# A change to a kernel

A Trainium2 kernel in raw Bass. Each change is traced through the code before it is run; then its result is given, and at the end why.

## The inputs

From the reference program:

~~~python
kernel_name = 'mk_sandwich_d2_jaxref_r4_8460d9'
~~~

The reference program's inputs, by name, type and shape:

~~~text
L0_attn_tokens: float32 [2, 1024, 512]
L0_attn_Wqg: float32 [512, 3072]
L0_attn_Wkv: float32 [512, 3072]
L0_attn_Wo: float32 [2048, 512]
L0_attn_ls_iaw: float32 [16]
L0_attn_ls_hws: float32 [16]
L0_ffn_gate_up_packed: int32 [2816, 64]
L0_ffn_gate_up_scales: float16 [4, 2816]
L0_ffn_down_packed: int32 [512, 176]
L0_ffn_down_scales: float16 [11, 512]
L1_attn_Wq: float32 [512, 512]
L1_attn_Wk: float32 [128, 512]
L1_attn_Wv: float32 [128, 512]
L1_attn_Wo: float32 [512, 512]
L1_ffn_gate_w: float32 [1408, 512]
L1_ffn_up_w: float32 [1408, 512]
L1_ffn_down_w: float32 [512, 1408]
L1_ffn_gate_s: float32 [1408]
L1_ffn_up_s: float32 [1408]
L1_ffn_down_s: float32 [512]
~~~

## The kernel

This version passes the check below. Parts that the changes do not touch are left out, as marked.

~~~python
import math
from collections import namedtuple
from contextlib import ExitStack
import concourse.bass as bass
from concourse import mybir
F32 = mybir.dt.float32
F32R = mybir.dt.float32r
BF16 = mybir.dt.bfloat16
F16 = mybir.dt.float16
I32 = mybir.dt.int32
ALU = mybir.AluOpType
ACT = mybir.ActivationFunctionType
AX = mybir.AxisListType
P = 128
B, N, D = 2, 1024, 512
NT = N // P
KD = D // P
H0, DK, DV = 16, 64, 128
HW = DK + DV
INTER = 1408
KI = INTER // P
G1, GS1, HD1 = 8, 4, 16
C1 = D + 2 * G1 * HD1
LN_EPS, RMS_EPS, NORM_EPS = 1e-5, 1e-6, 1e-12
RSQRT_MAGIC = float(0x5F3759DF)
OTHER = 27 * N
PAIRS = ((0, 0), (0, 1), (1, 0))
def place(t):
    return (t + NT // 2) % NT
class Stage:
    def __init__(self, nc, name):
        self.nc, self.name, self.ctx, self.sems = nc, name, ExitStack(), []
    def __enter__(self):
        return self
# ... lines 35 to 41 stand in the diff
                if i + 1 == len(numbers) or numbers[i + 1] != n + 1:
                    self.nc.sync.sem_clear(range(first, n + 1))
            self.nc.all_engine_barrier()
        return self.ctx.__exit__(*e)
    def part(self, name):
        p = Stage(self.nc, name)
        p.ctx, p.sems = self.ctx, self.sems
        return p
    def sb(self, name, shape, dt=F32):
        return self.ctx.enter_context(self.nc.sbuf_tensor(f"{self.name}_{name}", shape, dt))
    def ps(self, name, shape=(P, 512), dt=F32):
        return self.ctx.enter_context(self.nc.psum_tensor(f"{self.name}_{name}", list(shape), dt))
    def sem(self, name):
        s = self.ctx.enter_context(self.nc.semaphore(f"{self.name}_{name}"))
        self.sems.append(s)
        return s
class Region:
    def __init__(self, nc, base, tag, lo=0):
        self.nc, self.base, self.tag, self.at = nc, base, tag, lo
    def sb(self, name, shape, dt=F32):
        t = self.nc.alloc_sbuf_tensor_at(f"{self.tag}_{name}", shape, dt, offset=self.base + 4 * self.at)
        self.at += math.prod(shape[1:]) * {F32: 4, F32R: 4, I32: 4, F16: 2}[dt] // 4
        return t
class Extra:
    def sync(self, sp, t):
        pass
    def tensor(self, pe, t):
        pass
    def scalar(self, act, t):
        pass
    def vector(self, dve, t):
        pass
class Chain:
    def __init__(self, eng, sem):
        self.eng, self.sem, self.count, self.base = eng, sem, 0, 0
    def __call__(self, ins):
        self.mark(ins)
        self.settle()
    def mark(self, ins):
        ins.then_inc(self.sem, 1)
        self.count += 1
    def settle(self):
        self.eng.wait_ge(self.sem, self.base + self.count)
    def body(self, base):
        self.base, self.count = base, 0
def rsqrt(link, dve, y, x, tmp):
    link(dve.tensor_scalar(y.bitcast(I32), x.bitcast(I32), -0.5, RSQRT_MAGIC, ALU.mult, ALU.add))
    for _ in range(3):
        link(dve.scalar_tensor_tensor(out=tmp, in0=y, scalar=-0.5, in1=x, op0=ALU.mult, op1=ALU.mult))
        link(dve.tensor_tensor(tmp, tmp, y, ALU.mult))
        link(dve.scalar_tensor_tensor(out=y, in0=tmp, scalar=1.5, in1=y, op0=ALU.add, op1=ALU.mult))
RSQRT_LINKS = 10
_S2 = -(0.5 ** (1 / 3))
_S1 = (-_S2 / 2) ** (1 / 3)
_S0 = -((_S1 / 2) ** (1 / 3))
# ... lines 97 to 101 left out
        link(dve.scalar_tensor_tensor(out=tmp, in0=x, scalar=y, in1=y, op0=ALU.mult, op1=ALU.mult))
        link(dve.scalar_tensor_tensor(out=y, in0=tmp, scalar=-3 * scale * scale, in1=y, op0=ALU.add, op1=ALU.mult))
# ... lines 104 to 106 left out
def constants(nc, st, K):
    s_fill, s_ident, s_scal, s_e, s_fillm = (st.sem(n) for n in ("fill", "ident", "scal", "e", "fillm"))
    raw = st.sb("raw", [P, 2, H0])
    with nc.Block() as block:
        @block.sync
        def _(sp):
            for j, name in enumerate(("ls_iaw", "ls_hws")):
                sp.dma_start(raw[:, j, :], K[name].rearrange("(o h) -> o h", o=1).to_broadcast([P, H0])).then_inc(s_scal, 16)
        @block.gpsimd
        def _(pool):
            pool.memset(K["ident"][:], 0.0).then_inc(s_fill, 1)
            pool.wait_ge(s_fill, 1)
# ... lines 119 to 131 left out
        def _(dve):
# ... lines 133 to 136 left out
            link = Chain(dve, s_fill)
# ... lines 138 to 141 left out
class EnterTokens:
    SLOTS = 6
    def __init__(self, st, mem, tr_ps, K, x_in, prefetch=()):
        self.K, self.x_in, self.prefetch, self.tr_ps = K, x_in, prefetch, tr_ps
        self.x = [mem.sb(f"x{i}", [P, D]) for i in range(self.SLOTS)]
# ... lines 147 to 149 left out
        self.s_load = [st.sem(f"load{t}") for t in range(NT)]
        self.s_stat, self.s_hat, self.s_tr, self.s_dve = st.sem("stat"), st.sem("hat"), st.sem("tr"), st.sem("dve")
        self.s_xt_hi, self.s_xt_lo, self.s_prefetch = st.sem("xt_hi"), st.sem("xt_lo"), st.sem("prefetch")
        self.links = 0
    def load(self, sp, t):
        if t >= self.SLOTS:
            sp.wait_ge(self.s_tr, t - self.SLOTS + 1)
        sp.dma_start(self.x[t % self.SLOTS][:], self.x_in(t)).then_inc(self.s_load[t], 16)
# ... lines 158 to 163 left out
    def moments(self, dve, half):
        link = Chain(dve, self.s_dve)
        link.body(self.links)
        tiles = range(half * NT // 2, (half + 1) * NT // 2)
        cols = slice(half * NT // 2, (half + 1) * NT // 2)
        for t in tiles:
            dve.wait_ge(self.s_load[t], 16)
            link.mark(dve.bn_stats(self.stats[:, t, :], self.x[t % self.SLOTS][:]))
        link.settle()
        dve.memset(self.spare[:], 0.0)
        for t in tiles:
# ... lines 175 to 182 left out
    def hat(self, act, t):
        act.wait_ge(self.s_stat, 2 * t // NT + 1)
        x = self.x[t % self.SLOTS]
        act.activation(x[:], x[:], ACT.Identity, bias=self.shift[:, t:t + 1], scale=self.rstd[:, t:t + 1]).then_inc(self.s_hat, 1)
    def transposes(self, pe, t):
# ... lines 188 to 190 left out
        for k in range(KD):
            tr = pe.transpose(self.tr_ps[t % 2][:, k * P:(k + 1) * P], self.x[t % self.SLOTS][:, k * P:(k + 1) * P], self.K["ident"][:])
        tr.then_inc(self.s_tr, 1)
    def xt_hi(self, act, t):
        act.wait_ge(self.s_tr, t + 1)
        act.activation(self.K["xT"][0][:, :, t * P:(t + 1) * P], self.tr_ps[t % 2][:].rearrange("p (k n) -> p k n", k=KD),
                       ACT.Copy).then_inc(self.s_xt_hi, 1)
    def xt_lo(self, dve, t):
        xT, dst = self.K["xT"], slice(t * P, (t + 1) * P)
        dve.wait_ge(self.s_xt_hi, t + 1)
        dve.tensor_tensor(xT[1][:, :, dst], self.tr_ps[t % 2][:].rearrange("p (k n) -> p k n", k=KD),
                          xT[0][:, :, dst].bitcast(F32), ALU.subtract).then_inc(self.s_xt_lo, 1)
# ... lines 203 to 235 left out
def finish_tokens(st, mem, K, x_in, x_out, *, kc, src, w, y_ps, tr_ps=None, norm="layer", y_scale=None, more=True, bufs=None, chunks=None,
# ... lines 237 to 240 left out
    else:
        chunks = ((0, (kc + 1) // 2), ((kc + 1) // 2, kc))
        lhs = [[[mem.sb(f"lhs{c}{part}", [P, chunks[c][1] - chunks[c][0], P], F32R) for part in range(2)]] for c in range(2)]
# ... lines 244 to 257 left out
    s_load, s_store = [st.sem("load0"), st.sem("load1")], [st.sem("store0"), st.sem("store1")]
    s_u, s_new, s_stat, s_hat, s_tr = st.sem("u"), st.sem("new"), st.sem("stat"), st.sem("hat"), st.sem("tr")
    s_lhs_hi, s_lhs_lo, s_mm = st.sem("lhs_hi"), st.sem("lhs_lo"), st.sem("mm")
    s_xt_hi, s_xt_lo, s_dve = st.sem("xt_hi"), st.sem("xt_lo"), st.sem("dve")
# ... lines 262 to 324 left out
    def split_hi(act, t, c):
# ... lines 326 to 329 left out
        act.activation(part_of(t, c)[0][:], source(t, c), ACT.Copy).then_inc(s_lhs_hi, 1)
    def scalar(act):
        def xt_hi(t):
            act.wait_ge(s_tr, t + 1)
            act.activation(xT[0][:, :, t * P:(t + 1) * P], tr_ps[t % 2][:].rearrange("p (k n) -> p k n", k=KD),
                           ACT.Copy).then_inc(s_xt_hi, 1)
# ... lines 336 to 367 left out
    def split_lo(dve, t, c):
        dve.wait_ge(s_lhs_hi, nth[t, c] + 1)
        dve.tensor_tensor(part_of(t, c)[1][:], source(t, c), part_of(t, c)[0][:].bitcast(F32), ALU.subtract).then_inc(s_lhs_lo, 1)
    def vector(dve):
        link = Chain(dve, s_dve)
        def xt_lo(t):
            dst = slice(t * P, (t + 1) * P)
            dve.wait_ge(s_xt_hi, t + 1)
            dve.tensor_tensor(xT[1][:, :, dst], tr_ps[t % 2][:].rearrange("p (k n) -> p k n", k=KD),
                              xT[0][:, :, dst].bitcast(F32), ALU.subtract).then_inc(s_xt_lo, 1)
# ... lines 378 to 456 left out
def layer0_heads(nc, st, mem, K, Wqg, Wkv, fill_ps, sim_ps, agg_ps, wo, out0):
    ident, ident_r, xT, scal, oT = K["ident"], K["ident_r"], K["xT"], K["scal"], K["oT"]
    HALF = NT // 2
# ... lines 460 to 484 left out
    s_wraw, s_whi, s_wlo = st.sem("wraw"), st.sem("whi"), st.sem("wlo")
    s_fill, s_free = st.sem("fill"), st.sem("free")
    s_sim, s_aff, s_attn, s_core = st.sem("sim"), st.sem("aff"), st.sem("attn"), st.sem("core")
    s_sq, s_sums, s_qks, s_vn = st.sem("sq"), st.sem("sums"), st.sem("qks"), st.sem("vn")
    s_th, s_silu, s_gate = st.sem("th"), st.sem("silu"), st.sem("gate")
    s_agg, s_asq, s_n, s_tn, s_o = st.sem("agg"), st.sem("asq"), st.sem("n"), st.sem("tn"), st.sem("o")
    s_hc, s_dve = st.sem("hc"), st.sem("dve")
# ... lines 492 to 503 left out
    def sync(sp):
# ... lines 505 to 512 left out
        sp.wait_ge(s_fill, fill_base(H0 - 2, True) + NT)
# ... lines 514 to 519 left out
    def tensor(pe):
        pe.sem_inc(s_core, 2)
        def project(n, j, base):
# ... lines 523 to 530 left out
            mm.then_inc(s_fill, 1)
        def transposes_qk(n, half, base, fs=(0, 1, 2)):
            pe.wait_ge(s_qks, 2 * n + half + 1)
            for f in fs:
# ... lines 535 to 538 left out
                tr.then_inc(s_fill, 1)
        def transposes_out(n, base):
            pe.wait_ge(s_o, n + 1)
            for f in range(2):
# ... lines 543 to 545 left out
                tr.then_inc(s_fill, 1)
        def similar(n, e, j):
# ... lines 548 to 550 left out
            for c in range(2):
                out, cols = sim_ps[j % 2][:, c * 512:(c + 1) * 512], slice(c * 512, (c + 1) * 512)
# ... lines 553 to 596 left out
    def transposes_last(pe):
        base = fill_base(H0 - 1, True) + OUT
        pe.wait_ge(s_o, H0)
        for f in range(2):
# ... lines 601 to 603 left out
            tr.then_inc(s_fill, 1)
    def scalar(act):
# ... lines 606 to 608 left out
        def weights_hi(n):
            act.wait_ge(s_wraw, 48 * n + 48)
            act.activation(w[0][:], (K["w_raw"] if isinstance(n, int) and n == 0 else w_raw)[:], ACT.Copy).then_inc(s_whi, 1)
        def read_projected(n, j, base):
            if j == 0 and not (isinstance(n, int) and n == 0):
                act.wait_ge(s_vn, n)
            act.wait_ge(s_fill, base + j + 1)
            act.activation(qkvg[:, j, :], fill_ps[j % 2][:, 0:W3], ACT.Copy).then_inc(s_free, 1)
# ... lines 617 to 621 left out
        def read_qk(e, half, base, fs=(0, 1, 2)):
            cols = slice(half * 512, (half + 1) * 512)
            for f in fs:
                dst = (q_hl[e], q_lh[e], k_hl)[f]
                act.wait_ge(s_fill, base + f + 1)
                act.activation(dst[:, cols], fill_ps[(half + f) % 2][:], ACT.Copy).then_inc(s_free, 1)
        def read_out(n, base):
            for f in range(2):
                act.wait_ge(s_fill, base + f + 1)
                act.activation(oT[:, f * HALF:(f + 1) * HALF, bass.ds(n, 1), :].rearrange("p t a n -> p t (a n)"),
                               fill_ps[f][:].rearrange("p (t n) -> p t n", t=HALF), ACT.Copy).then_inc(s_free, 1)
# ... lines 633 to 643 left out
        def sums_out(n):
            act.wait_ge(s_core, NT * n + NT + 2)
            act.activation(agg[:], agg_ps[:], ACT.Copy).then_inc(s_agg, 1)
# ... lines 647 to 722 left out
    def vector(dve):
        dve.sem_inc(s_attn, 2)
        dve.sem_inc(s_sums, 1)
        link = Chain(dve, s_dve)
        def weights_lo(n):
            dve.wait_ge(s_whi, n + 1)
            dve.tensor_tensor(w[1][:], (K["w_raw"] if isinstance(n, int) and n == 0 else w_raw)[:], w[0][:].bitcast(F32),
                              ALU.subtract).then_inc(s_wlo, 1)
# ... lines 731 to 741 left out
        def split_qk(n, half):
            tiles = slice(half * HALF, (half + 1) * HALF)
            link(dve.tensor_tensor(qkn[:], qkvg[:, tiles, 0:SV].rearrange("p t (a d) -> p t a d", a=2),
                                   rn[:, :, 0:2].unsqueeze(3).to_broadcast([P, HALF, 2, DK]), ALU.mult))
            link(dve.tensor_copy(qks[:, tiles, :, 0, :], qkn[:]))
            link(dve.tensor_tensor(qks[:, tiles, :, 1, :], qkn[:], qks[:, tiles, :, 0, :].bitcast(F32), ALU.subtract))
            dve.tensor_copy(qks[:, tiles, :, 2, :], qkn[:]).then_inc(s_qks, 1)
        def values(n, e, half):
            tiles = slice(half * HALF, (half + 1) * HALF)
            ins = dve.tensor_tensor(vn[e][:, tiles, :], qkvg[:, tiles, SV:SG],
                                    rn[:, :, 2:3].to_broadcast([P, HALF, DV]), ALU.mult)
# ... lines 753 to 771 left out
        def out_gate(n, e):
# ... lines 773 to 776 left out
            link(dve.tensor_tensor(gate[e][:], gate[e][:], e_rn[:].unsqueeze(2).to_broadcast([P, NT, DV]), ALU.mult))
# ... lines 778 to 841 left out
class SplitWeights:
    def __init__(self, st, w, src, kc, cols, bufs=4, mem=None):
        self.w, self.src, self.kc, self.BUFS = w, src, kc, bufs
        self.raw = [(mem or st).sb(f"wraw{i}", [P, cols]) for i in range(bufs)]
        self.s_raw = [st.sem(f"sw_raw{i}") for i in range(bufs)]
        self.s_hi, self.s_lo = st.sem("sw_hi"), st.sem("sw_lo")
# ... lines 848 to 854 left out
    def split_hi_one(self, act, k):
        act.wait_ge(self.s_raw[k % self.BUFS], 16 * (k // self.BUFS + 1))
        act.activation(self.w[0][:, k, :], self.raw[k % self.BUFS][:], ACT.Copy).then_inc(self.s_hi, 1)
# ... lines 858 to 860 left out
    def split_lo_one(self, dve, k):
        dve.wait_ge(self.s_hi, k + 1)
        dve.tensor_tensor(self.w[1][:, k, :], self.raw[k % self.BUFS][:], self.w[0][:, k, :].bitcast(F32),
                          ALU.subtract).then_inc(self.s_lo, 1)
# ... lines 865 to 869 left out
class Fp4Weights:
    def __init__(self, st, mem, gu_words, gu_scales, down_words, down_scales, shift):
# ... lines 872 to 880 left out
        self.s_const, self.const_count = st.sem("const"), 16
    def load_constants(self, sp):
        sp.dma_start(self.shift[:], self.shift_dram).then_inc(self.s_const, 16)
    def load_gu(self, sp, raw, s_raw, i):
        sp.dma_start(raw[:].rearrange("p k a o -> p (k a o)"), self.words["gu"][i].unsqueeze(1).to_broadcast([16, 8, KD * 2 * P])).then_inc(s_raw, 16)
        sp.dma_start(self.sc_gu[:], self.gu_scales[i].unsqueeze(0).to_broadcast([P, KD * 2 * P])).then_inc(s_raw, 16)
    def load_down(self, sp, raw, s_raw, i):
        sp.dma_start(raw[:], self.words["down"][i].unsqueeze(1).to_broadcast([16, 8, D])).then_inc(s_raw, 16)
        sp.dma_start(self.sc_down[:], self.down_scales[i].unsqueeze(0).to_broadcast([P, D])).then_inc(s_raw, 16)
# ... lines 890 to 903 left out
class PlainWeights:
    def __init__(self, st, gate_t, up_t, down_t, gate_s, up_s):
# ... lines 906 to 911 left out
        self.s_const, self.const_count = st.sem("const"), 32
# ... lines 913 to 920 left out
class GateUp:
    ITEMS = [(0, 0), (1, 0), (0, 1), (1, 1)] + [(i, c) for i in range(2, KI) for c in range(2)]
    def __init__(self, st, mem, K, W, gu_ps, hT, wd, x_ready=None, sil_mem=None, flip=0):
# ... lines 924 to 926 left out
        self.w = [[mem.sb(f"w{e}{part}", [P, KD, 2, P], F32R) for part in range(2)] for e in range(2)]
# ... lines 928 to 931 left out
        self.s_rawg, self.s_rawd, self.s_valg, self.s_vald = (st.sem(x) for x in ("rawg", "rawd", "valg", "vald"))
        self.s_hig, self.s_hid, self.s_log, self.s_lod = (st.sem(x) for x in ("hig", "hid", "log", "lod"))
        self.s_mm, self.s_sil, self.s_h, self.s_dve = (st.sem(x) for x in ("mm", "sil", "h", "dve"))
# ... lines 935 to 1023 left out
    def value(self, dve, raw, which, s_val):
        link = Chain(dve, self.s_dve)
        link.body(self.links)
        for before in ("gu", "down"):
# ... lines 1028 to 1032 left out
    def lo_gu(self, dve, i):
        dve.wait_ge(self.s_hig, i + 1)
        dve.tensor_tensor(self.w[i % 2][1][:], self.val_gu[:], self.w[i % 2][0][:].bitcast(F32), ALU.subtract).then_inc(self.s_log, 1)
        if self.fp4:
            dve.wait_ge(self.s_log, i + 1)
    def lo_down(self, dve, i):
# ... lines 1039 to 1044 left out
        dve.tensor_tensor(self.wd[1][:, i, :], self.val_down[:], self.wd[0][:, i, :].bitcast(F32), ALU.subtract).then_inc(self.s_lod, 1)
# ... lines 1046 to 1082 left out
class QkvProjection(Extra):
    def __init__(self, st, w_mem, raw_free, K, src, ps, qkv, x_ready):
# ... lines 1085 to 1087 left out
        self.w, self.xT, self.ps, self.qkv, self.x_ready = w, K["xT"], ps, qkv, x_ready
        self.s_mm, self.s_q, self.s_kv = st.sem("mm"), st.sem("q"), st.sem("kv")
# ... lines 1090 to 1101 left out
    def read_q(self, act, t):
        act.wait_ge(self.s_mm, 2 * t + 1)
        act.activation(self.qkv[:, place(t), 0:D], self.ps[t % 2][0][:], ACT.Copy).then_inc(self.s_q, 1)
    def read_kv(self, dve, t):
        dve.wait_ge(self.s_mm, 2 * t + 2)
        dve.tensor_copy(self.qkv[:, place(t), D:C1], self.ps[t % 2][1][:, 0:C1 - D]).then_inc(self.s_kv, 1)
# ... lines 1108 to 1117 left out
        if 1 <= t <= KD:
            self.weights.split_hi_one(act, t - 1)
        for i in self.AT.get(t, ()):
            self.read_q(act, i)
    def vector(self, dve, t):
        if 1 <= t <= KD:
            self.weights.split_lo_one(dve, t - 1)
        for i in self.AT.get(t, ()):
            if i < 4:
                self.read_kv(dve, i)
class GateUpAhead(Extra):
    def __init__(self, gu, first, second, free=None):
        self.gu, self.first, self.second, self.free = gu, first, second, free
    def sync(self, sp, t):
        if t == self.first - 2:
            if self.free:
                self.free(sp)
            self.gu.load_gu(sp, 0)
            self.gu.W.load_constants(sp)
        if t == self.second - (0 if self.free else 2):
            self.gu.load_gu(sp, 1)
    def tensor(self, pe, t):
        if t == NT - 1:
            self.gu.item(pe, 0)
        if t == NT:
            self.gu.item(pe, 1, (0,))
        if t == NT + 1:
            self.gu.item(pe, 1, (1,))
    def scalar(self, act, t):
        if t == self.first:
            self.gu.hi_gu(act, 0)
        if t == self.second:
            self.gu.hi_gu(act, 1)
        if t == NT - 1:
            self.gu.silu(act, 0)
    def vector(self, dve, t):
        if t == self.first:
            self.gu.decode(dve, 0)
            self.gu.lo_gu(dve, 0)
        if t == self.second:
            self.gu.decode(dve, 1)
            self.gu.lo_gu(dve, 1)
        if t == NT:
            self.gu.product(dve, 0)
class OutWeights:
    def __init__(self, st, hi, raw, lo, src):
        self.w, self.raw, self.src = (hi, lo), raw, src
        self.s_raw, self.s_hi, self.s_lo = [st.sem(f"wo_raw{i}") for i in range(H0)], st.sem("wo_hi"), st.sem("wo_lo")
    def load(self, sp, k):
        sp.dma_start(self.raw[:, k, :], self.src[:, k, :]).then_inc(self.s_raw[k], 16)
    def split_hi(self, act, k):
        act.wait_ge(self.s_raw[k], 16)
        act.activation(self.w[0][:, k, :], self.raw[:, k, :], ACT.Copy).then_inc(self.s_hi, 1)
    def split_lo(self, pool, k):
        pool.wait_ge(self.s_hi, k + 1)
# ... lines 1173 to 1178 stand in the diff
    def sync(self, sp, t):
        if t == -1:
            for i in range(EnterTokens.SLOTS):
                self.e.load(sp, i)
        if t == 1:
            self.e.fetch(sp)
        if t == 4:
            for i in range(EnterTokens.SLOTS, NT):
                self.e.load(sp, i)
    def tensor(self, pe, t):
        for i in {2: (0, 1), 3: (2, 3), 6: (4, 5), 7: (6, 7)}.get(t, ()):
            self.e.transposes(pe, i)
    def scalar(self, act, t):
        for i in {2: (0, 1), 3: (2, 3), 6: (4, 5), 7: (6, 7)}.get(t, ()):
            self.e.xt_hi(act, i)
        for i in {1: (0, 1), 2: (2, 3), 5: (4, 5), 6: (6, 7)}.get(t, ()):
            self.e.hat(act, i)
    def vector(self, dve, t):
        for i in {2: (0, 1), 3: (2, 3), 6: (4, 5), 7: (6, 7)}.get(t, ()):
            self.e.xt_lo(dve, i)
        if t == 0:
            self.e.moments(dve, 0)
        if t == 5:
            self.e.moments(dve, 1)
def layer1_heads(nc, st, mem, late, K, qkv_proj, down, fill_ps, p1_ps, p2_ps, sum_ps):
    ident, ident_r, ident_b, mask_q, mask_k = (K[x] for x in ("ident", "ident_r", "ident_b", "mask_q", "mask_k"))
    qkv, ctx = K["qkv"], K["ctx"]
    HALF, BANKS, RING, LAG, TRIPLE = NT // 2, 3, 6, 4, 3
    ROWS, MROW, PAIR = 64, 3 * HD1, 2
    ex = [[mem.sb(f"ex{c}{j}", [P, 512]) for j in range(GS1)] for c in range(RING)]
    qa = [mem.sb(f"qa{e}", [P, NT, PAIR, P], F32R) for e in range(2)]
    ka = [mem.sb(f"ka{e}", [P, NT, P], F32R) for e in range(2)]
    va = [mem.sb(f"va{e}", [P, NT, 32]) for e in range(2)]
    qt = [[late.sb(f"qt{e}{p}", [P, N], F32R) for p in range(PAIR)] for e in range(TRIPLE)]
    kt = [late.sb(f"kt{e}", [P, N], F32R) for e in range(TRIPLE)]
    mx = [mem.sb(f"mx{p}", [P, 2, NT, 2]) for p in range(PAIR)]
    mm_ = mem.sb("m", [P, 2, NT])
    sums = mem.sb("sums", [P, N])
    causal = mem.sb("causal", [P, 512])
    rden = mem.sb("rden", [P, HALF, GS1])
    assert mem.at <= OTHER - NT * C1 and late.at <= 2 * HALF * 2 * N
    s_ka, s_qa, s_va = st.sem("ka"), st.sem("qa"), st.sem("va")
# ... lines 1221 to 1227 stand in the diff
            used = min(512, (i + 1) * P - lo)
            P1.append((i, lo, max(used, 256), used))
    P2 = []
    for h in range(2):
        for k in range(4 * h + 4):
            first = max(0, k * P - h * 512)
            P2.append((h, k, min(first, 256), first))
    SLOTS, NP1 = len(P2), len(P1)
    ORDER = [(s, 0) for s in range(LAG)]
    for s in range(SLOTS):
        ORDER.append((s, 1))
        if s + LAG < SLOTS:
            ORDER.append((s + LAG, 0))
    STEPS = len(ORDER)
    LAST = [ORDER.index((s, 1)) for s in range(SLOTS)]
    assert STEPS == PAIR * NP1
    def weigh_at(n):
        return [s for s in range(SLOTS) if LAST[s] + 3 == n]
    def fills(g):
        out = [(3, "m", g, 1, 0), (5, "m", g, 1, 1)] if g >= 0 else []
        if g >= 1:
            out += [(6, "o", g - 1, 0, 0), (7, "o", g - 1, 0, 1)]
        if g + 1 < G1:
            out += [(9, "q", g + 1, 1, 0), (10, "q", g + 1, 1, 1), (20, "m", g + 1, 0, 0), (22, "m", g + 1, 0, 1)]
        if g < 0:
            out += [(4, "k", 0, 0, 1), (4, "q", 0, 0, 1)]
        if g + 2 < G1:
# ... lines 1255 to 1261 stand in the diff
        AT[x[1] == "o"] += 1
# ... lines 1263 to 1268 stand in the diff
            _, kind, g, p, h = x
            if kind == "k":
                pe.wait_ge(s_ka, g + 2 if g else h + 1)
            if kind == "q":
                pe.wait_ge(s_qa, g + 2 if g else h + 1)
            if kind == "m":
                pe.wait_ge(s_mq, PAIR * g + p + 1)
            if kind == "o":
                pe.wait_ge(s_sum, 2 * g + h + 2)
            n = FILLED[x[1:]]
            if n > 1:
                pe.wait_ge(*FREED[FILL_ORDER[n - 2]])
            for t in range(HALF):
                tile, cols = h * HALF + t, slice(t * P, (t + 1) * P)
                if kind == "k":
                    tr = pe.transpose(fill_ps[:, cols].bitcast(F32R), ka[g % 2][:, place(tile), :], ident_r[:])
                elif kind == "o":
                    tr = pe.transpose(fill_ps[:, cols], sums[:, tile * P:(tile + 1) * P], ident[:])
                else:
                    tr = pe.transpose(fill_ps[:, cols].bitcast(F32R), qa[g % 2][:, place(tile), p, :], ident_r[:])
            tr.then_inc(s_fill, 1)
        def pass1(g, p, c):
            i, lo, n, used = P1[c]
            if c == 0:
                pe.wait_ge(*FREED["q", g, p, 0 if g == 0 and p == 0 else 1])
            if c == EARLY and g == 0 and p == 0:
                pe.wait_ge(*FREED["q", 0, 0, 1])
            for h in range(2):
                at = 2 * (NP1 * (PAIR * g + p) + c) + h
                rows = slice(ROWS * h, ROWS * h + MROW)
                pe.wait_ge(s_max, at + 1)
                mm = pe.matmul(p1_ps[at % BANKS][:, 0:n], qt[g % TRIPLE][p][rows, i * P:(i + 1) * P],
                               kt[g % TRIPLE][rows, lo:lo + n], start=True, stop=True)
                mm.then_inc(s_p1, 1)
        def pass2(g, n):
            s, p = ORDER[n]
            h2, k, lo, first = P2[s]
            diag = k * P - h2 * 512
            if s == 0:
                pe.wait_ge(*FREED["m", g, p, 0])
            if s == HALF:
                pe.wait_ge(*FREED["m", g, p, 1])
            if diag >= 0:
                for h in range(2):
                    at = 2 * (STEPS * g + n) + h
                    pe.wait_ge(s_exp, at + 1)
                    pe.matmul(p2_ps[at % BANKS][:, diag:diag + P], ident_b[:], mask_k[:], start=True, stop=False, skip_group_check=True)
            for h in range(2):
                at = 2 * (STEPS * g + n) + h
                rows = slice(ROWS * h, ROWS * h + ROWS)
                pe.wait_ge(s_exp, at + 1)
                pe.matmul(p2_ps[at % BANKS][:, lo:512], kt[g % TRIPLE][rows, k * P:(k + 1) * P],
                          qt[g % TRIPLE][p][rows, h2 * 512 + lo:(h2 + 1) * 512], start=(diag < 0), stop=True,
                          skip_group_check=True).then_inc(s_p2, 1)
        def weigh(g, s):
# ... lines 1324 to 1326 left out
            if s == 0:
                pe.wait_ge(s_va, g + 2)
            pe.wait_ge(s_exp, 2 * (STEPS * g + LAST[s]) + 2 + BANKS)
            for j in range(GS1):
                mm = pe.matmul(sum_ps[32 * j:32 * j + 32, first:512], va[g % 2][:, place(k), :],
                               ex[s % RING][j][:, first:512], start=(k == 0), stop=(k == 4 * h + 3))
            mm.then_inc(s_av, 1)
        def turn(g):
            todo = fills(g)
            for n in range(STEPS):
                for x in todo:
                    if x[0] == n:
                        fill(x)
                if g >= 0:
                    pass2(g, n)
                if g + 1 < G1 and (g >= 0 or n >= EARLY):
                    pass1(g + 1, n // NP1, n % NP1)
                if g >= 0:
                    for s in weigh_at(n):
                        weigh(g, s)
                if g >= 1:
                    for s in weigh_at(n + STEPS):
                        weigh(g - 1, s)
        qkv_proj.project(pe, 5)
        for x in FIRST:
            fill(x)
        pe.wait_ge(down.s_xt_lo, NT)
        pass1(0, 0, 0)
        pass1(0, 0, 1)
        qkv_proj.project(pe, 6)
        pass1(0, 0, 2)
        pass1(0, 0, 3)
        qkv_proj.project(pe, 7)
        for g in range(-1, G1):
            turn(g)
        for n in range(3):
            for s in weigh_at(n + STEPS):
                weigh(G1 - 1, s)
        for x in TAIL:
            fill(x)
    def scalar(act):
        act.sem_inc(s_exp, BANKS)
        act.sem_inc(s_sum, 1)
        def read_fill(x):
            _, kind, g, p, h = x
            act.wait_ge(s_fill, FILLED[x[1:]])
            cols = slice(h * 512, (h + 1) * 512)
            dst = kt[g % TRIPLE] if kind == "k" else qt[g % TRIPLE][p]
            act.activation(dst[:, cols], fill_ps[:], ACT.Copy).then_inc(s_free, 1)
        def exps(g, n):
            s, p = ORDER[n]
            h2, k, lo, first = P2[s]
            for h in range(2):
                at = 2 * (STEPS * g + n) + h
                act.wait_ge(s_p2, at + 1)
# ... lines 1382 to 1387 stand in the diff
                act.wait_ge(s_fill, FILLED["o", g - 1, 0, h])
            act.activation(sums[:, h * 512:(h + 1) * 512], sum_ps[:], ACT.Copy).then_inc(s_sum, 1)
        def turn(g):
            todo = fills(g)
            for n in range(STEPS):
                for x in todo:
                    if x[0] == n and x[1] != "o":
                        read_fill(x)
                if g >= 1 and n == 3:
# ... lines 1397 to 1402 stand in the diff
        for p in range(2):
            act.wait_ge(down.s_store[p], 16 * (NT // 2))
        for x in FIRST:
            read_fill(x)
        qkv_proj.read_q(act, 6)
        qkv_proj.read_q(act, 7)
        for g in range(-1, G1):
            turn(g)
        sums_out(G1 - 1, 1)
    def gpsimd(pool):
        link = Chain(pool, s_pool)
        def pads():
            pool.wait_ge(down.s_lhs_lo, 2 * NT)
            for e in range(2):
                spare = ka[e][:].rearrange("p t (h r) -> p t h r", h=2)
                link(pool.memset(spare[:, :, :, MROW:ROWS].bitcast(F32), 0.0))
                link(pool.memset(spare[:, :, :, MROW:MROW + 2].bitcast(F32), -1.0))
                link(pool.memset(qa[e][:].rearrange("p t a (h r) -> p (t a h) r", h=2)[:, :, MROW:ROWS].bitcast(F32), 0.0))
# ... lines 1421 to 1450 stand in the diff
        qkv_proj.read_kv(dve, 4)
        for p in range(PAIR):
# ... lines 1453 to 1458 stand in the diff
                at = 2 * (NP1 * (PAIR * g + p) + c) + h
                dve.wait_ge(s_p1, at + 1)
                scores, best = p1_ps[at % BANKS][:, 0:used], mx[p][:, h, place(i), lo // 512:lo // 512 + 1]
                if i * P < lo + used:
                    dve.tensor_tensor_reduce(out=scores, in0=scores, in1=causal[:, 512 - used:512], scale=1.0, scalar=-3.0e38,
                                             op0=ALU.add, op1=ALU.max, accum_out=best).then_inc(s_max, 1)
                else:
                    dve.tensor_reduce(best, scores, AX.X, ALU.max).then_inc(s_max, 1)
            if c == NP1 - 1:
                q2 = qa[g % 2][:, :, p, :].rearrange("p t (h r) -> p h t r", h=2)
                dve.wait_ge(s_max, 2 * NP1 * (PAIR * g + p + 1) + BANKS)
                link(dve.tensor_tensor(mm_[:], mx[p][:, :, :, 0], mx[p][:, :, :, 1], ALU.max))
                link(dve.tensor_copy(q2[:, :, :, MROW], mm_[:]))
                dve.tensor_tensor(q2[:, :, :, MROW + 1], mm_[:], q2[:, :, :, MROW].bitcast(F32), ALU.subtract).then_inc(s_mq, 1)
                dve.wait_ge(s_mq, PAIR * g + p + 1)
        def output(x):
            _, _, g, _, h = x
            dve.wait_ge(s_fill, FILLED[x[1:]])
            y = fill_ps[:].rearrange("p (t j c) -> p t j c", t=HALF, j=GS1)
            link(dve.reciprocal(rden[:], y[:, :, :, HD1]))
            dst = ctx[:, h * HALF:(h + 1) * HALF, g * GS1 * HD1:(g + 1) * GS1 * HD1].rearrange("p t (j d) -> p t j d", j=GS1)
            dve.tensor_tensor(dst, y[:, :, :, 0:HD1], rden[:].unsqueeze(3).to_broadcast([P, HALF, GS1, HD1]), ALU.mult).then_inc(s_freeo, 1)
            dve.wait_ge(s_freeo, 2 * g + h + 1)
        def turn(g):
            todo = fills(g)
            for n in range(STEPS):
# ... lines 1485 to 1490 stand in the diff
        maxima(0, 0, 0)
        maxima(0, 0, 1)
        qkv_proj.read_kv(dve, 6)
        maxima(0, 0, 2)
        maxima(0, 0, 3)
        qkv_proj.read_kv(dve, 7)
        for g in range(-1, G1):
            turn(g)
        for x in TAIL:
            output(x)
    return tensor, scalar, gpsimd, vector
class OutTokens:
    def __init__(self, st, K, x_in, x_out, ctx, chi, clo, w, weights, y_ps, tr_ps, x_sb, gu):
        self.K, self.x_in, self.x_out, self.ctx, self.chi, self.clo = K, x_in, x_out, ctx, chi, clo
        self.w, self.weights, self.y_ps, self.tr_ps, self.u, self.gu = w, weights, y_ps, tr_ps, x_sb, gu
        self.new = [st.sb(f"new{i}", [P, D]) for i in range(2)]
        self.spare = st.sb("spare", [P, 1])
        self.stats, self.mv = st.sb("stats", [P, NT, 6]), [st.sb(f"mv{i}", [P, NT, 2]) for i in range(2)]
        self.rstd, self.shift = ([st.sb(f"{x}{i}", [P, NT]) for i in range(2)] for x in ("rstd", "shift"))
        self.var, self.tmp = st.sb("var", [P, NT]), st.sb("tmp", [P, NT])
        self.s_load, self.s_store = [st.sem(f"load{t}") for t in range(NT)], [st.sem(f"store{p}") for p in range(2)]
        self.s_ctr, self.s_chi, self.s_clo, self.s_mm = (st.sem(x) for x in ("ctr", "chi", "clo", "mm"))
        self.s_u, self.s_new, self.s_stat, self.s_hat = (st.sem(x) for x in ("u", "new", "stat", "hat"))
        self.s_tr, self.s_xt_hi, self.s_xt_lo, self.s_dve = (st.sem(x) for x in ("tr", "xt_hi", "xt_lo", "dve"))
    def sync(self, sp):
        def load(t):
            sp.dma_start(self.u[t][:], self.x_in(t)).then_inc(self.s_load[t], 16)
        self.weights.load(sp)
        for t in range(NT // 2):
            load(t)
        self.gu.load_gu(sp, 0)
        self.gu.W.load_constants(sp)
        for t in range(NT // 2, NT):
            load(t)
        self.gu.load_gu(sp, 1)
        for t in range(NT):
            sp.wait_ge(self.s_new, t + 1)
            sp.dma_start(self.x_out(t), self.new[t % 2][:]).then_inc(self.s_store[t % 2], 16)
    def stored(self, sp):
        for p in range(2):
            sp.wait_ge(self.s_store[p], 16 * (NT // 2))
    def tensor(self, pe):
        def ctx_transposes(t):
            if t >= 2:
                pe.wait_ge(self.s_clo, t - 1)
            for k in range(KD):
                tr = pe.transpose(self.tr_ps[t % 2][:, k * P:(k + 1) * P], self.ctx[:, t, k * P:(k + 1) * P], self.K["ident"][:])
            tr.then_inc(self.s_ctr, 1)
        def product(t):
            pe.wait_ge(self.s_clo, t + 1)
            if t >= len(self.y_ps):
                pe.wait_ge(self.s_u, t - len(self.y_ps) + 1)
            for k in range(KD):
                if t == 0:
                    self.weights.ready(pe, k)
# ... lines 1546 to 1570 left out
    def scalar(self, act):
        def ctx_hi(t):
            act.wait_ge(self.s_ctr, t + 1)
            act.activation(self.chi[:, :, t * P:(t + 1) * P], self.tr_ps[t % 2][:].rearrange("p (k n) -> p k n", k=KD), ACT.Copy).then_inc(self.s_chi, 1)
# ... lines 1575 to 1583 left out
        def xt_hi(t):
            act.wait_ge(self.s_tr, t + 1)
            act.activation(self.K["xT"][0][:, :, t * P:(t + 1) * P], self.tr_ps[t % 2][:].rearrange("p (k n) -> p k n", k=KD),
                           ACT.Copy).then_inc(self.s_xt_hi, 1)
# ... lines 1588 to 1609 left out
    def vector(self, dve):
        link = Chain(dve, self.s_dve)
        def ctx_lo(t):
            cols = slice(t * P, (t + 1) * P)
            dve.wait_ge(self.s_chi, t + 1)
            dve.tensor_tensor(self.clo[:, :, cols], self.tr_ps[t % 2][:].rearrange("p (k n) -> p k n", k=KD),
                              self.chi[:, :, cols].bitcast(F32), ALU.subtract).then_inc(self.s_clo, 1)
        def xt_lo(t):
            xT, cols = self.K["xT"], slice(t * P, (t + 1) * P)
            dve.wait_ge(self.s_xt_hi, t + 1)
            dve.tensor_tensor(xT[1][:, :, cols], self.tr_ps[t % 2][:].rearrange("p (k n) -> p k n", k=KD),
                              xT[0][:, :, cols].bitcast(F32), ALU.subtract).then_inc(self.s_xt_lo, 1)
# ... lines 1622 to 1624 left out
        def root(half, which):
            lo = half * NT // 2
            cols = slice(lo, lo + 4)
# ... lines 1628 to 1672 left out
def program(nc, T, out, stages=99):
    ctx = ExitStack()
    with ctx:
        def sb(name, shape, dt=F32):
            return ctx.enter_context(nc.sbuf_tensor(name, shape, dt))
        K = {"ident": sb("ident", [P, P]), "ident_r": sb("ident_r", [P, P], F32R), "ident_b": sb("ident_b", [P, P], BF16),
# ... lines 1679 to 1682 left out
        X = nc.sbuf_base - 4 * H0 * N
# ... lines 1684 to 1694 left out
        for b in range(B):
# ... lines 1696 to 1700 left out
            with Stage(nc, "layer0" + tag) as st:
                heads_st, out_st, gu_st, down_st, qkv_st = (st.part(x + tag) for x in ("heads0", "out0", "gu0", "down0", "qkv1"))
                late_st = st.part("heads1" + tag)
# ... lines 1704 to 1711 left out
                def at(lo, part, base=Y):
                    return Region(nc, base, part + tag, lo)
# ... lines 1714 to 1718 left out
                lhs = [[[at(18432 + part * 1024, "out0").sb(f"lhs0{part}", [P, 8, P], F32R) for part in range(2)]],
                       [[at(20480 + part * 1024, "out0").sb(f"lhs1{part}", [P, 7, P], F32R) for part in range(2)]],
                       [[at(22528 + i * 256 + part * P, "out0").sb(f"lhs2{i}{part}", [P, 1, P], F32R) for part in range(2)] for i in range(2)]]
# ... lines 1722 to 1736 left out
                K["qkv"] = at(OTHER - NT * C1, "qkv1").sb("qkv", [P, NT, C1])
                qkv = QkvProjection(qkv_st, at(0, "qkv1", X), lambda sp: sp.wait_ge(gu.s_mm, 4 * KI), K, T["Wqkv1"], gu_ps, K["qkv"],
                                    lambda pe, t: pe.wait_ge(down.s_xt_lo, t + 1))
                down = finish_tokens(down_st, at(low.at, "down0", X), K, tile_of(mid[0], b), tile_of(mid[1], b), kc=KI, src=hT, w=wd, norm="rms",
                                     y_ps=y_ps, tr_ps=tr_ps, w_ready=gu.down_ready, src_ready=gu.h_ready, extra=qkv)
                late = Region(nc, X, "heads1" + tag, LATE)
                heads1 = layer1_heads(nc, late_st, at(0, "heads1"), late, K, qkv, down, y_ps[0], [y_ps[1], *tr_ps], [*gu_ps[1], gu_ps[0][0]], gu_ps[0][1])
# ... lines 1744 to 1782 left out
            with Stage(nc, "ffn1" + tag) as st:
                out_st, gu_st, down_st = st.part("out1" + tag), st.part("gu1" + tag), st.part("down1" + tag)
# ... lines 1785 to 1800 left out
                ds, s_ds = down_st.sb("down_s", [P, D]), down_st.sem("ds")
                if b + 1 < B:
                    enter = EnterTokens(st.part("in" + "ab"[b + 1]), Region(nc, X, "in" + "ab"[b + 1], SPARE), tr_ps, K, tile_of(x0, b + 1), first_head)
# ... lines 1804 to 1814 left out
                with nc.Block() as block:
                    @block.sync
                    def _(sp):
                        out1.sync(sp)
                        sp.dma_start(ds[:], T["down_s"].unsqueeze(0).to_broadcast([P, D])).then_inc(s_ds, 16)
# ... lines 1820 to 1856 left out
def kernel(**inputs):
# ... lines 1858 to 1862 left out
    T = {k: nc.dram_tensor(f"in_{k}", arrays[k].shape, mybir.dt.from_np(arrays[k].dtype), kind="ExternalInput").ap() for k in _IN}
# ... lines 1864 to 1867 left out
~~~

## The check

Each version is built for the chip and then run in the instruction-level simulator with its race detector on. The run must end, and the outputs must be finite and agree with the reference within bounds. A version can fail by a data race, a semaphore race, a deadlock, NaN or inf, wrong values, a read of memory that it has not written, or a refusal by the build. The simulator fills memory that was never written with NaN and refuses most reads of bytes that still belong to an earlier tile. The race detector takes semaphore waits and drains, with what follows from them, as order. Queue order serves between TensorE's matmuls and transposes, except in the row-tile case below; on another engine it does not order a compute instruction's write after an earlier compute instruction's read, whatever the distance. It also counts as data races, when nothing orders them, two engines on one PSUM bank and 32-partition quadrant, reads included; two matmuls from different row tiles of one tiling mode into one bank and quadrant; and two Pool instructions in which different Q7 cores both read or both write the same 16 partitions, the cores being counted from each operand's start partition. A wait on an engine's compute instruction covers its earlier compute instructions. Most reads of SBUF or PSUM bytes last written under another tensor's name are refused, padding included.

## Change 1, to the kernel above

~~~diff
--- before.py
+++ after.py
@@ -35,7 +35,6 @@
     def __exit__(self, *e):
         if e[0] is None:
             numbers = sorted(s.num for s in self.sems)
-            print(self.name,numbers)
             for i, n in enumerate(numbers):
                 if i == 0 or numbers[i - 1] != n - 1:
                     first = n
@@ -1173,6 +1172,7 @@
         pool.tensor_tensor(self.w[1][:, k, :], self.raw[:, k, :], self.w[0][:, k, :].bitcast(F32), ALU.subtract).then_inc(self.s_lo, 1)
     def ready(self, pe, k):
         pe.wait_ge(self.s_lo, k + 1)
+Build = namedtuple("Build", "ks vs qs k2 q4 part")
 class EnterAhead(Extra):
     def __init__(self, e):
         self.e = e
@@ -1221,7 +1221,7 @@
     s_fill, s_free, s_freeo = st.sem("fill"), st.sem("free"), st.sem("freeo")
     s_p1, s_max, s_mq = st.sem("p1"), st.sem("max"), st.sem("mq")
     s_p2, s_exp, s_av, s_sum = st.sem("p2"), st.sem("exp"), st.sem("av"), st.sem("sum")
-    s_dve, s_pool = st.sem("dve"), st.sem("pool")
+    s_dve, s_pool, s_copy = st.sem("dve"), st.sem("pool"), st.sem("copy")
     P1 = []
     for i in range(NT):
         for lo in range(0, (i + 1) * P, 512):
@@ -1255,7 +1255,7 @@
             out += [(14, "k", g + 2, 0, 0), (15, "k", g + 2, 0, 1), (17, "q", g + 2, 0, 0), (18, "q", g + 2, 0, 1)]
         return sorted(out)
     FIRST = [(0, "k", 0, 0, 0), (0, "q", 0, 0, 0)]
-    EARLY = 4
+    EARLY, PADS = 4, 10
     TAIL = [(0, "o", G1 - 1, 0, 0), (0, "o", G1 - 1, 0, 1)]
     FILLED, FREED, AT = {}, {}, [0, 0]
     for x in FIRST + [y for g in range(-1, G1) for y in fills(g)] + TAIL:
@@ -1263,6 +1263,14 @@
         FILLED[x[1:]] = sum(AT)
         FREED[x[1:]] = (s_freeo if x[1] == "o" else s_free, AT[x[1] == "o"])
     FILL_ORDER = sorted(FILLED, key=FILLED.get)
+    def views(g, tiles):
+        ks = qkv[:, tiles, D + g * HD1:D + (g + 1) * HD1].unsqueeze(2).to_broadcast([P, tiles.stop - tiles.start, 2, HD1])
+        vs = qkv[:, tiles, D + G1 * HD1 + g * HD1:D + G1 * HD1 + (g + 1) * HD1]
+        qs = qkv[:, tiles, g * GS1 * HD1:(g + 1) * GS1 * HD1].rearrange("p t (j d) -> p t j d", j=GS1)
+        k2 = ka[g % 2][:, tiles, :].rearrange("p t (h r) -> p t h r", h=2)
+        q4 = qa[g % 2][:, tiles].rearrange("p t a (h r) -> p t (a h) r", h=2)
+        return Build(ks, vs, qs, k2, q4, [slice(i * HD1, (i + 1) * HD1) for i in range(3)])
+    ALL = slice(0, NT)
     def tensor(pe):
         pe.sem_inc(s_av, RING)
         def fill(x):
@@ -1382,6 +1390,23 @@
                 act.wait_ge(s_av, SLOTS * g + s + 1)
                 act.activation(ex[s % RING][2 * p + h][:, first:512], p2_ps[at % BANKS][:, first:512], ACT.Exp,
                                scale=HD1 ** -0.5).then_inc(s_exp, 1)
+        def copies_k(g):
+            if g >= 2:
+                act.wait_ge(s_fill, FILLED["m", g - 2, 1, 1])
+            else:
+                act.wait_ge(s_pool, PADS)
+            v = views(g, ALL)
+            act.activation(v.k2[:, :, :, v.part[0]], v.ks, ACT.Copy).then_inc(s_copy, 1)
+            act.activation(v.k2[:, :, :, v.part[2]], v.ks, ACT.Copy).then_inc(s_copy, 1)
+        def copies_q(g):
+            v = views(g, ALL)
+            act.activation(v.q4[:, :, :, v.part[0]], v.qs, ACT.Copy).then_inc(s_copy, 1)
+            act.activation(v.q4[:, :, :, v.part[1]], v.qs, ACT.Copy).then_inc(s_copy, 1)
+        def copy_v(g):
+            if g >= 2:
+                act.wait_ge(s_av, SLOTS * (g - 1) + RING)
+            act.wait_ge(s_va, g + 1)
+            act.activation(va[g % 2][:, :, 0:HD1], views(g, ALL).vs, ACT.Copy).then_inc(s_va, 1)
         def sums_out(g, h):
             act.wait_ge(s_av, SLOTS * g + (HALF if h == 0 else SLOTS) + RING)
             if g >= 1:
@@ -1397,6 +1422,12 @@
                     sums_out(g - 1, 1)
                 if g >= 0 and n == LAST[HALF - 1] + 4:
                     sums_out(g, 0)
+                if g + 2 < G1 and n == 7:
+                    copies_k(g + 2)
+                if g + 2 < G1 and n == 9:
+                    copies_q(g + 2)
+                if 0 <= g < G1 - 1 and n == 4:
+                    copy_v(g + 1)
                 if g >= 0:
                     exps(g, n)
         qkv_proj.read_q(act, 5)
@@ -1421,30 +1452,19 @@
                 link(pool.memset(va[e][:], 0.0))
                 link(pool.memset(va[e][:, :, HD1:HD1 + 1], 1.0))
         def build(g, tiles):
-            ks = qkv[:, tiles, D + g * HD1:D + (g + 1) * HD1].unsqueeze(2).to_broadcast([P, tiles.stop - tiles.start, 2, HD1])
-            vs = qkv[:, tiles, D + G1 * HD1 + g * HD1:D + G1 * HD1 + (g + 1) * HD1]
-            qs = qkv[:, tiles, g * GS1 * HD1:(g + 1) * GS1 * HD1].rearrange("p t (j d) -> p t j d", j=GS1)
-            k2 = ka[g % 2][:, tiles, :].rearrange("p t (h r) -> p t h r", h=2)
-            q4 = qa[g % 2][:, tiles].rearrange("p t a (h r) -> p t (a h) r", h=2)
-            part = [slice(i * HD1, (i + 1) * HD1) for i in range(3)]
-            link(pool.tensor_copy(k2[:, :, :, part[0]], ks))
-            pool.tensor_copy(k2[:, :, :, part[2]], ks)
-            pool.tensor_tensor(k2[:, :, :, part[1]], ks, k2[:, :, :, part[0]].bitcast(F32), ALU.subtract).then_inc(s_ka, 1)
-            link(pool.tensor_copy(q4[:, :, :, part[0]], qs))
-            pool.tensor_copy(q4[:, :, :, part[1]], qs)
-            pool.tensor_tensor(q4[:, :, :, part[2]], qs, q4[:, :, :, part[0]].bitcast(F32), ALU.subtract).then_inc(s_qa, 1)
-            if g >= 2:
-                pool.wait_ge(s_av, SLOTS * (g - 1) + RING)
-            pool.tensor_copy(va[g % 2][:, tiles, 0:HD1], vs).then_inc(s_va, 1)
+            v = views(g, tiles)
+            link(pool.tensor_copy(v.k2[:, :, :, v.part[0]], v.ks))
+            pool.tensor_copy(v.k2[:, :, :, v.part[2]], v.ks)
+            pool.tensor_tensor(v.k2[:, :, :, v.part[1]], v.ks, v.k2[:, :, :, v.part[0]].bitcast(F32), ALU.subtract).then_inc(s_ka, 1)
+            link(pool.tensor_copy(v.q4[:, :, :, v.part[0]], v.qs))
+            pool.tensor_copy(v.q4[:, :, :, v.part[1]], v.qs)
+            pool.tensor_tensor(v.q4[:, :, :, v.part[2]], v.qs, v.q4[:, :, :, v.part[0]].bitcast(F32), ALU.subtract).then_inc(s_qa, 1)
+            pool.tensor_copy(va[g % 2][:, tiles, 0:HD1], v.vs).then_inc(s_va, 1)
         pads()
         for h in range(2):
             pool.wait_ge(qkv_proj.s_q, HALF * (h + 1))
             pool.wait_ge(qkv_proj.s_kv, HALF * (h + 1))
             build(0, slice(HALF * (1 - h), HALF * (2 - h)))
-        for g in range(1, G1):
-            if g >= 2:
-                pool.wait_ge(s_fill, FILLED["m", g - 2, 1, 1])
-            build(g, slice(0, NT))
     def vector(dve):
         link = Chain(dve, s_dve)
         dve.sem_inc(s_max, BANKS)
@@ -1453,6 +1473,16 @@
             link(dve.memset(mx[p][:], -3.0e38))
         dve.memset(causal[:, 0:512 - P], 0.0)
         link(dve.tensor_copy(causal[:, 512 - P:512], mask_q[:]))
+        def low_k(g):
+            dve.wait_ge(s_copy, 4 * (g - 1) + 2)
+            dve.wait_ge(s_ka, g + 1)
+            v = views(g, ALL)
+            dve.tensor_tensor(v.k2[:, :, :, v.part[1]], v.ks, v.k2[:, :, :, v.part[0]].bitcast(F32), ALU.subtract).then_inc(s_ka, 1)
+        def low_q(g):
+            dve.wait_ge(s_copy, 4 * g)
+            dve.wait_ge(s_qa, g + 1)
+            v = views(g, ALL)
+            dve.tensor_tensor(v.q4[:, :, :, v.part[2]], v.qs, v.q4[:, :, :, v.part[0]].bitcast(F32), ALU.subtract).then_inc(s_qa, 1)
         def maxima(g, p, c):
             i, lo, n, used = P1[c]
             for h in range(2):
@@ -1485,6 +1515,10 @@
                 for x in todo:
                     if x[0] == n and x[1] == "o":
                         output(x)
+                if g + 2 < G1 and n == 9:
+                    low_k(g + 2)
+                if g + 2 < G1 and n == 11:
+                    low_q(g + 2)
                 if g + 1 < G1 and (g >= 0 or n >= EARLY):
                     maxima(g + 1, n // NP1, n % NP1)
         qkv_proj.read_kv(dve, 5)
~~~

### Trace

1. Hunks in order.
- `Stage.__exit__`: the debug `print` goes.
- `Build` namedtuple is added at module level; `namedtuple` is imported.
- New semaphore `s_copy` in `late_st`.
- `EARLY, PADS = 4, 10`.
- `views(g, tiles)` gathers slices of `qkv`, `ka[g%2]`, `qa[g%2]`; `ALL` covers tiles 0..7.
- Scalar: `copies_k`, `copies_q`, `copy_v` write `ka`, `qa`, `va`; they are called in `turn` at n=7, 9 and 4.
- Pool: `build` uses `views`; the loop over g=1..7 goes, with its waits on `s_fill` and `s_av`.
- Vector: `low_k`, `low_q` write the low parts and increment `s_ka`, `s_qa`; called at n=9 and 11.

2. Constants. P1 has 4 + 4·2 = 12 entries, so NP1=12. P2 has 4 + 8, so SLOTS=12 and STEPS=24, which matches `assert STEPS == PAIR * NP1`. All called steps lie below 24. Calls guarded by `g + 2 < G1` run for turns -1..5, hence groups 1..7; `0 <= g < G1 - 1` gives `copy_v(1..7)`. Group 0 stays with Pool. Every group is built once.

3. Does PADS=10 match? Per `e`, `pads` links three memsets (two on `spare`, one on `qa`) and two on `va`: 5·2 = 10, each through `link` on `s_pool`. Later build links only raise the count, and each link waits before the next. `act.wait_ge(s_pool, PADS)` therefore means that all pads have landed.

4. Does ACT read `qkv` too early in `copies_k(1)`, which has no wait on `s_kv`? At turn -1, n=4, ACT runs `read_fill` for ("k",0,0,1). That fill waits `s_ka` >= h+1 = 2, incremented by Pool's second half, which comes after `pool.wait_ge(qkv_proj.s_kv, 8)` and `s_q` >= 8. So at n=7 the k and v columns from VectorE are ordered. ACT's own `read_q` writes are ordered by the same chain, which matters because a queue does not make a same-engine read-after-write safe. `low_k(1)` reading VectorE's own `read_kv` output inherits the order through `s_copy`.

5. `s_copy` counts: `copies_k(1)` 1,2; `copies_q(1)` 3,4; `copies_k(2)` 5,6; and so on. `low_k(g)` waits 4(g-1)+2: 2, 6, ..., 26. `low_q(g)` waits 4g: 4, 8, ..., 28. These are the exact counts, and ACT is the only incrementer.

6. `s_ka` now has two incrementers. Pool gives 1 and 2; `low_k(1)` waits 2 before giving 3, `low_k(7)` waits 8 and gives 9. PE's wait for group g is g+2: 3 for g=1, 9 for g=7. No VectorE increment can stand in for a Pool one. `s_qa` repeats this with g+1 and g+2. For `s_va`, `copy_v(g)` waits g+1 and makes it g+2, what `weigh` asks for at s=0. No ambiguous increment.

7. Write-after-read on `ka`/`qa`, middle trip g=4 in turn 2. `copies_k(4)` at n=7 waits `FILLED["m", 2, 1, 1]`, a fill issued at n=5 of turn 2. It is the last reader of `qa[0]` for group 2; k(2) and q(2) fills precede it on PE. `copies_q(4)` has no wait of its own but follows on the same ACT queue after that wait. VectorE's earlier reads of part 0 by `low_k(2)` and `low_q(2)` were ordered before PE by `s_ka`, `s_qa`, so ACT's overwrite follows them too. `low_k(4)` and `low_q(4)` come after `s_copy`, so they follow the same PE reads. For g=2 the prior readers and writers are Pool's `build(0)`, whose increments PE waited for; Pool's unlinked second copies precede those incrementing instructions.

8. For g=1 no earlier group used `ka[1]`, `qa[1]`, but older tensors may share the region. Pool's pads wait `down.s_lhs_lo` 2·NT; ACT waits the pads and a PE fill, VectorE waits ACT. The region layout is left out; the new accesses come behind Pool's former gate and a later PE fill as well.

9. Are all transposed columns written? Each 64-row half has 0:16, 16:32, 32:48 from copies and lows, and 48:64 from pads. For k, part 0 and part 2 are high, part 1 low; for q, parts 0 and 1 high, part 2 low, as in the Pool build. `maxima` writes 48 and 49 only, so bytes stay disjoint from the new writers.

10. `va`. `copy_v(g)` waits `s_av` >= 12(g-1)+6. `s_av` starts at RING=6, so this means groups 0..g-2 are weighed. For g=3 in turn 2, the last weighs of group 1 occur on PE at n<=2, and ACT reaches `copy_v` at n=4. The earlier `sums_out(g-1, 1)` at n=3 needs them as well. For g=1 only pads touched `va[1]`, closed by `s_va` >= 2.

11. Deadlock? PE at n=14 of a turn waits `low_k`; VectorE gets there at n=9 after `maxima` up to n=8, which need PE only through n=8. ACT reaches n=7 after exps through n=6, needing PE n=6, and the fill of n=5. `low_q` at n=11 needs ACT at n=9, whose `read_fill` needs PE's q fill at n=9. PE to n=9 needs VectorE maxima of about n=7 (three banks, two halves per step) and exps about as far back. In turn -1 there are no exps, and the same relations hold. Each edge points to an earlier step or to earlier work of the same step, so no cycle appears.

12. Operand legality. Copies are SBUF to SBUF with three free dims ([8,2,16], [8,4,16], [8,16]), fp32 in and F32R or fp32 out; `split_hi` already writes F32R through `ACT.Copy`. The Trainium skill lists copy among the shared filler functions of every activation table set, so Exp and Copy need not thrash. VectorE's two SBUF inputs both start at partition 0, so the different-quadrant hang does not arise. No PSUM bank is added.

13. One extra semaphore joins `late_st`, which shares the stage's list to clear; the full count cannot be formed from the printed lines, and growth is one. No SBUF is added.

14. Weighing: no fault was followed to a failure. The riskiest access is ACT's overwrite of `qa[g%2]` in `copies_q`, which lacks its own wait; `act.wait_ge(s_fill, FILLED["m", g - 2, 1, 1])` in `copies_k`, earlier on that queue, closes it. The version is expected to pass.

Verdict before the run: it passes the check (chance of passing: 89 in 100).

### Result

The version passed the check. It also gave the right result on a Trainium2 chip.

## Why change 1 passed

A near version failed with a data race:

~~~text
RaceCondition: Single-core race (core 0)
READ(heads1a_va0_439) without proper synchronization with prior op WRITE(heads1a_va0_439) which is Pool instruction #36, but this READ is only synchronized with Pool instructions through #35.
Prior Instruction I-12902 :  PL TensorCopy out=[dt.float32@heads1a_va0_439_set:[[256, 128], [32, 4], [1, 16]]] in=[dt.float32@qkv1a_qkv_394_set+640:[[6144, 128], [768, 4], [1, 16]]]  update:S[heads1a_va]++1
[cut]
~~~

From that version to this one:

~~~diff
--- before.py
+++ after.py
@@ -1406,4 +1406,5 @@
             if g >= 2:
                 act.wait_ge(s_av, SLOTS * (g - 1) + RING)
+            act.wait_ge(s_va, g + 1)
             act.activation(va[g % 2][:, :, 0:HD1], views(g, ALL).vs, ACT.Copy).then_inc(s_va, 1)
         def sums_out(g, h):
@@ -1475,8 +1476,10 @@
         def low_k(g):
             dve.wait_ge(s_copy, 4 * (g - 1) + 2)
+            dve.wait_ge(s_ka, g + 1)
             v = views(g, ALL)
             dve.tensor_tensor(v.k2[:, :, :, v.part[1]], v.ks, v.k2[:, :, :, v.part[0]].bitcast(F32), ALU.subtract).then_inc(s_ka, 1)
         def low_q(g):
             dve.wait_ge(s_copy, 4 * g)
+            dve.wait_ge(s_qa, g + 1)
             v = views(g, ALL)
             dve.tensor_tensor(v.q4[:, :, :, v.part[2]], v.qs, v.q4[:, :, :, v.part[0]].bitcast(F32), ALU.subtract).then_inc(s_qa, 1)
~~~

The weakest place is `s_va`, which after the change is raised by Pool's two `build(0, ...)` calls and by ACT's `copy_v`. PE waits in `weigh` with `pe.wait_ge(s_va, g + 2)`, so group 0 needs 2.

Without a wait, `copy_v(1)` at turn 0, n=4 could raise `s_va` from 1 to 2 before Pool's second value copy. ACT's earlier fills imply only the second `s_ka` and `s_qa` increments, and Pool issues both before its `va` copy. The line `act.wait_ge(s_va, g + 1)` makes ACT wait for 2 first and give 3.

The near version lacked it. Its message names Pool #36, a four-tile copy from `qkv`+640 into `va0` with `update:S[heads1a_va]++1`. Offset 640 is D + G1·HD1, tiles 0 to 3, so this is the second build's copy. The reader is not named; likely it is the group 0 `weigh` matmul.

The rule, from the code and the message: a count reached through another engine's increment does not order the missing one. The added `s_ka` and `s_qa` waits do the same for `low_k` and `low_q`; no message shows those failing, and the fills before n=7 already order group 1.

The trace in hindsight. Step 6 decided it: "`copy_v(g)` waits g+1 and makes it g+2", so no ACT increment can replace a Pool one. The near run confirms that this is the live risk.

Step 14 ranks "ACT's overwrite of `qa[g%2]` in `copies_q`" as riskiest; the near failure was on `va0`.

Step 12 gives "three free dims" for a list that includes `[8,16]`, which has two.

The recounted numbers hold: 10 pads, NP1 12, STEPS 24, the `s_copy` waits 2 to 28, and the last weigh of a group at n=2.

Step 8 rested on the left-out region layout, and step 13 on a semaphore total that is not printed; the pass settles both for this kernel.

To carry over. When part of a producer's work moves to another engine that increments the same semaphore, check that its first increment waits for all of the old producer's increments, and that earlier waits on other semaphores really cover the last one.
